# A change to a kernel

A Trainium2 kernel in raw Bass. Each change is traced through the code before it is run; then its result is given, and at the end why.

## The inputs

From the reference program:

~~~python
kernel_name = 'mk_gnn_preln_d4_gnn_r8_104db3'
~~~

The reference program's inputs, by name, type and shape:

~~~text
x: float32 [6250, 128]
src: int32 [106250]
dst: int32 [106250]
edge_weight: float32 [106250]
L0_gnn_Wq: float32 [128, 128]
L0_gnn_bq: float32 [128]
L0_gnn_Wk: float32 [128, 128]
L0_gnn_bk: float32 [128]
L0_gnn_Wv: float32 [128, 128]
L0_gnn_bv: float32 [128]
L0_gnn_Ws: float32 [128, 128]
L0_gnn_bs: float32 [128]
L0_gnn_Wg: float32 [384, 1]
L0_gnn_bg: float32 [1]
L0_gnn_gamma: float32 [128]
L0_gnn_beta: float32 [128]
L0_gnn_alpha: float32 []
L1_gnn_mlp_w1: float32 [256, 64]
L1_gnn_mlp_b1: float32 [64]
L1_gnn_mlp_w2: float32 [64, 1]
L1_gnn_mlp_b2: float32 [1]
L1_gnn_conv_w: float32 [128, 128]
L1_gnn_conv_b: float32 [128]
L2_gnn_W1: float32 [128, 128]
L2_gnn_b1: float32 [128]
L2_gnn_W2: float32 [128, 128]
L2_gnn_b2: float32 [128]
L3_gnn_W: float32 [4, 128, 32]
L3_gnn_a_l: float32 [4, 32, 1]
L3_gnn_a_r: float32 [4, 32, 1]
L3_gnn_bias: float32 [128]
~~~

## The kernel

This version passes the check below. Parts that the changes do not touch are left out, as marked.

~~~python
import concourse.bass as bass
from concourse import mybir
from contextlib import ExitStack
fp32 = mybir.dt.float32
i32 = mybir.dt.int32
ALU = mybir.AluOpType
ACT = mybir.ActivationFunctionType
AX = mybir.AxisListType.X
P = 128
N = 6250
E = 106250
F = 128
H = 4
D = F // H
NB = -(-N // P)
NTAIL = N - (NB - 1) * P
NPAD = NB * P
TB = 8
T = -(-E // (P * 32)) * 32
EP = T * P
BATCHES = T // TB
ROUNDS = BATCHES // 2
ROWS = NPAD + P
GB = 7
GROUPS = NB // GB
CH = 32
CT = T // CH
CE = CT * P
BIG = 1e30
SCALE = 1.0 / float(D) ** 0.5
assert NB % GB == 0 and T % CH == 0 and BATCHES % 2 == 0
class Chain:
    def __init__(self, eng, sem, start=0):
        self.eng, self.sem, self.start, self.n = eng, sem, start, 0
    def link(self, ins):
        self.n += 1
        ins.then_inc(self.sem, 1)
        self.eng.wait_ge(self.sem, self.start + self.n)
class Phase(ExitStack):
    def __init__(self, nc):
        super().__init__()
        self.nc, self.sems = nc, []
    def __exit__(self, *exc):
        if self.sems and exc[0] is None:
            self.nc.clear_and_free_semaphores(self.sems)
            self.nc.all_engine_barrier()
        return super().__exit__(*exc)
def gnn_kernel(nc, a, out):
    ctx = ExitStack()
    def sb(name, shape, dt=fp32, where=None):
        return (where or ctx).enter_context(nc.sbuf_tensor(name, shape, dt))
    def ps(where, name, shape):
        return where.enter_context(nc.psum_tensor(name, shape, fp32))
    def sem(where, name):
        s = nc.alloc_semaphore(name)
        where.sems.append(s)
        return s
    def dram(name, shape):
        return nc.dram_tensor(name, shape, fp32, kind="Internal").ap()
    tab_qv = dram("tab_qv", [ROWS, 2 * F])
    tab_k = dram("tab_k", [ROWS, F])
    tab_a = dram("tab_a", [ROWS, F // 2])
    tab_b = dram("tab_b", [ROWS, F // 2])
    tab_row = dram("tab_row", [ROWS, F])
    tab_wh = dram("tab_wh", [ROWS, F + H])
    tab_er = dram("tab_er", [ROWS, H])
    spill = dram("spill", [P, T, F])
    with ctx:
        x_nat = sb("x_nat", [P, NB, F])
        keep = sb("keep", [P, NB, F])
        acc = sb("acc", [P, 2, ROWS])
        score = sb("score", [P, H * T])
        local = sb("local", [P, T + TB])
        src_idx = sb("src_idx", [P, T], i32)
        base = sb("base", [1, T + TB], i32)
        iota = sb("iota", [P, P])
        ident = sb("ident", [P, P])
        dinv = sb("dinv", [P, 2 * NB])
        w_of = {k: sb("w_" + k, [P, n]) for k, n in (("in", 4 * F), ("gate", 2 * F), ("gcn", F), ("mid", F),
                                                     ("gat", F + 2 * H))}
        b_in = sb("b_in", [P, 4 * F])
        b_gate = sb("b_gate", [P, F])
        wg = sb("wg", [P, 3, F])
        wgs = sb("wgs", [P, 2, F])
        att = sb("att", [P, 2 * H])
        gatT = sb("gatT", [P, F])
        ones = sb("ones", [1, 1])
        row_of = {k: sb("r_" + k, [P, F]) for k in ("gamma", "beta", "gcn", "mid", "gat", "out", "mlp")}
        col = sb("col", [P, 3])
        def of_batch(n):
            return score[:].rearrange("p (h t) -> p t h", h=H)[:, bass.ds(n * TB, TB), :]
        def bcast(v, n):
            return bass.AP(tensor=v.tensor, offset=v.offset, ap=[[0, P], [1, n]])
        with Phase(nc) as cx:
            dst_pt = sb("dst_pt", [P, T], i32, cx)
            base_all = sb("base_all", [P, T], i32, cx)
            zero = sb("zero", [P, 2 * F], fp32, cx)
            s_in = sem(cx, "s_in")
            s_zero = sem(cx, "s_zero")
            s_pad = sem(cx, "s_pad")
            s_io = sem(cx, "s_io")
            s_set = sem(cx, "s_set")
            s_ld = sem(cx, "s_ld")
            s_att = sem(cx, "s_att")
            s_gatT = sem(cx, "s_gatT")
            s_gatc = sem(cx, "s_gatc")
            s_wa = sem(cx, "s_wa")
            pW = ps(cx, "pW", [P, 2, F])
            with nc.Block() as block:
                @block.sync
                def _(sp):
                    sp.dma_start(dst_pt[:], a["dst_pt"]).then_inc(s_in, 16)
                    sp.dma_start(base_all[:], bass.AP(tensor=a["dst_pt"].tensor, offset=0, ap=[[0, P], [1, T]])
                                 ).then_inc(s_in, 16)
                    sp.dma_start(src_idx[:], a["src_pt"]).then_inc(s_in, 16)
                    sp.wait_ge(s_zero, 1)
                    sp.dma_start(x_nat[:, 0:NB - 1, :], a["x"][0:(NB - 1) * P, :].rearrange("(b p) f -> p b f", p=P)
                                 ).then_inc(s_in, 16)
                    sp.dma_start(x_nat[0:NTAIL, NB - 1, :], a["x"][(NB - 1) * P:N, :]).then_inc(s_in, 16)
                    loads = [(w_of["in"][:, k * F:(k + 1) * F], a["L0_gnn_W" + c]) for k, c in enumerate("qvks")]
                    loads += [(b_in[:, k * F:(k + 1) * F], bcast(a["L0_gnn_b" + c], F)) for k, c in enumerate("qvks")]
                    loads += [(w_of["gate"][:, 0:F // 2], a["L1_gnn_mlp_w1"][0:F, :]),
                              (w_of["gate"][:, F // 2:F], a["L1_gnn_mlp_w1"][F:2 * F, :]),
                              (w_of["gate"][:, F:2 * F], a["L1_gnn_conv_w"]),
                              (b_gate[:, F // 2:F], bcast(a["L1_gnn_mlp_b1"], F // 2)),
                              (wg[:].rearrange("p k f -> p (k f)"), bcast(a["L0_gnn_Wg"], 3 * F)),
                              (col[:, 0:1], bcast(a["L1_gnn_mlp_b2"], 1)), (col[:, 1:2], bcast(a["L0_gnn_bg"], 1)),
                              (col[:, 2:3], bcast(a["L0_gnn_alpha"], 1)),
                              (row_of["mlp"][:, 0:F // 2], bcast(a["L1_gnn_mlp_w2"], F // 2)),
                              (row_of["gamma"][:], bcast(a["L0_gnn_gamma"], F)),
                              (row_of["beta"][:], bcast(a["L0_gnn_beta"], F)),
                              (w_of["gcn"][:], a["L2_gnn_W1"]), (row_of["gcn"][:], bcast(a["L1_gnn_conv_b"], F)),
                              (w_of["mid"][:], a["L2_gnn_W2"]), (row_of["mid"][:], bcast(a["L2_gnn_b1"], F)),
                              (row_of["gat"][:], bcast(a["L2_gnn_b2"], F)),
                              (row_of["out"][:], bcast(a["L3_gnn_bias"], F))]
                    loads += [(w_of["gat"][:, h * D:(h + 1) * D], a["L3_gnn_W"][h]) for h in range(H)]
                    sp.wait_ge(s_zero, 1)
                    for to, of in loads:
                        sp.dma_start(to, of).then_inc(s_ld, 16)
                    for k, name in enumerate(("L3_gnn_a_l", "L3_gnn_a_r")):
                        for h in range(H):
                            sp.dma_start(att[h * D:(h + 1) * D, k * H + h:k * H + h + 1], a[name][h]).then_inc(s_att, 16)
                    tabs = (tab_qv, tab_k, tab_a, tab_b, tab_row, tab_wh, tab_er)
                    for t in tabs:
                        sp.dma_start(t[NPAD:ROWS, :], zero[:, 0:t.shape[1]]).then_inc(s_pad, 16)
                    sp.wait_ge(s_ld, 16 * len(loads))
                    sp.wait_ge(s_att, 16 * 2 * H)
                    sp.wait_ge(s_pad, 16 * len(tabs))
                    sp.wait_ge(s_in, 16 * 5)
                @block.gpsimd
                def _(pool):
                    nc.gpsimd.iota(iota[:], [[1, P]], base=0, channel_multiplier=0,
                                   allow_small_or_imprecise_dtypes=True).then_inc(s_io, 1)
                    nc.gpsimd.memset(ident[:], 0.0).then_inc(s_io, 1)
                    pool.wait_ge(s_io, 2)
                    nc.gpsimd.affine_select(out=ident[:], in_=ident[:], compare_op=ALU.not_equal, fill=1.0,
                                            base=0, pattern=[[-1, P]], channel_multiplier=1).then_inc(s_io, 1)
                @block.vector
                def _(dve):
                    nc.vector.memset(x_nat[:, NB - 1, :], 0.0)
                    nc.vector.memset(att[:], 0.0)
                    nc.vector.memset(b_gate[:], 0.0)
                    nc.vector.memset(zero[:], 0.0).then_inc(s_zero, 1)
                    nc.vector.memset(local[:], 0.0)
                    nc.vector.memset(base[:], 0)
                    nc.vector.memset(ones[:], 1.0).then_inc(s_set, 1)
                    dve.wait_ge(s_in, 16 * 5)
                    dve.wait_ge(s_set, 1)
                    nc.vector.tensor_tensor(local[:, 0:T], dst_pt[:], base_all[:], ALU.subtract)
                    nc.vector.tensor_copy(base[0:1, 0:T], dst_pt[0:1, :])
                    dve.wait_ge(s_ld, 16 * 29)
                    nc.vector.tensor_tensor(wgs[:, 0, :], wg[:, 0, :], wg[:, 2, :], ALU.add)
                    nc.vector.tensor_tensor(wgs[:, 1, :], wg[:, 1, :], wg[:, 2, :], ALU.subtract)
                    dve.wait_ge(s_gatT, 1)
                    nc.vector.tensor_copy(gatT[:], pW[:, 0, :]).then_inc(s_gatc, 1)
                    dve.wait_ge(s_wa, 1)
                    nc.vector.tensor_copy(w_of["gat"][:, F:F + 2 * H], pW[:, 1, 0:2 * H])
                @block.tensor
                def _(pe):
                    pe.wait_ge(s_ld, 16 * 29)
                    pe.wait_ge(s_io, 3)
                    nc.tensor.transpose(pW[:, 0, :], w_of["gat"][:, 0:F], ident[:]).then_inc(s_gatT, 1)
                    pe.wait_ge(s_gatc, 1)
                    pe.wait_ge(s_att, 16 * 2 * H)
                    nc.tensor.matmul(pW[:, 1, 0:2 * H], gatT[:], att[:], start=True, stop=True).then_inc(s_wa, 1)
        def onehot(dst, n):
            return nc.vector.tensor_tensor(dst, iota[:].unsqueeze(1).to_broadcast([P, TB, P]),
                                           local[:, bass.ds(n * TB, TB)].unsqueeze(2).to_broadcast([P, TB, P]),
                                           ALU.is_equal)
        def score_pass(layer):
            table, win = {0: (tab_qv, tab_k), 1: (tab_a, tab_b), 3: (tab_wh, tab_er)}[layer]
            RW, WW = table.shape[1], win.shape[1]
            spills = layer != 1
            v0 = F if layer == 0 else 0
            with Phase(nc) as cx:
                L = f"l{layer}_"
                idx = sb(L + "idx", [P, 2 * TB], i32, cx)
                rows = sb(L + "rows", [P, 2 * TB, RW], fp32, cx)
                hot = sb(L + "hot", [P, 2, TB, P], fp32, cx)
                hotT = sb(L + "hotT", [P, 2, TB, P], fp32, cx)
                winr = sb(L + "winr", [P, 2 * TB, WW], fp32, cx)
                pT = ps(cx, L + "pT", [P, TB, P])
                pK = ps(cx, L + "pK", [P, 2, TB, WW])
                s_rows = [sem(cx, L + f"s_rows{b}") for b in range(2)]
                s_win = [sem(cx, L + f"s_win{b}") for b in range(2)]
                s_spill = [sem(cx, L + f"s_spill{b}") for b in range(2)]
                s_idx = sem(cx, L + "s_idx")
                s_used = sem(cx, L + "s_used")
                s_hot = sem(cx, L + "s_hot")
                s_tr = sem(cx, L + "s_tr")
                s_hotT = sem(cx, L + "s_hotT")
                s_dst = sem(cx, L + "s_dst")
                s_chain = sem(cx, L + "s_chain")
                s_ew = sem(cx, L + "s_ew")
                if layer == 1:
                    pre = sb(L + "pre", [P, 2, TB, WW], fp32, cx)
                    act = sb(L + "act", [P, 2, TB, WW], fp32, cx)
                    logit = sb(L + "logit", [P, 2, TB], fp32, cx)
                    lo = sb(L + "lo", [P, 2, TB, P], fp32, cx)
                    hi = sb(L + "hi", [P, 2, TB, 2 * NB], fp32, cx)
                    dst_i = sb(L + "dst_i", [P, T], i32, cx)
                    dst_d = sb(L + "dst_d", [P, T], i32, cx)
                    dlo, dhi = acc[:, 0, 0:T], acc[:, 1, 0:T]
                    zer = sb(L + "zer", [P, P], fp32, cx)
                    pD = ps(cx, L + "pD", [P, 2 * NB])
                    s_dl = sem(cx, L + "s_dl")
                    s_pre = s_used
                    s_act = sem(cx, L + "s_act")
                    s_logit = sem(cx, L + "s_logit")
                    s_edge = sem(cx, L + "s_edge")
                    s_hi = sem(cx, L + "s_hi")
                    s_count = sem(cx, L + "s_count")
                    s_deg = sem(cx, L + "s_deg")
                    s_dend = sem(cx, L + "s_dend")
                    s_sqrt = sem(cx, L + "s_sqrt")
                    s_zer = sem(cx, L + "s_zer")
                if layer == 0:
                    prod = sb(L + "prod", [P, 2, TB, F], fp32, cx)
                if layer == 3:
                    lin = sb(L + "lin", [P, 2, TB, H], fp32, cx)
                    lnw = sb(L + "lnw", [P, T], fp32, cx)
                    s_lin = sem(cx, L + "s_lin")
                    s_lnc = sem(cx, L + "s_lnc")
                    s_lnw = sem(cx, L + "s_lnw")
                with nc.Block() as block:
                    @block.sync
                    def _(sp):
                        if layer == 1:
                            sp.dma_start(dst_i[:], a["dst_pt"]).then_inc(s_dl, 16)
                            sp.sem_inc(s_deg, 2)
                        if layer == 3:
                            sp.dma_start(lnw[:], a["ew_pt"]).then_inc(s_ew, 16)
                        sp.sem_inc(s_dst, 2)
                        for b in range(2):
                            sp.sem_inc(s_spill[b], 16)
                        regs = [sp.alloc_register(L + f"win{u}") for u in range(TB)]
                        def load_windows(n, b):
                            sp.load(regs, base[0:1, bass.ds(n * TB, TB)])
                            sp.wait_ge(s_dst, n + 1)
                            for u in range(TB):
                                at = sp.snap(regs[u], min_val=0, max_val=N)
                                sp.dma_start(winr[:, b * TB + u, :], win[bass.ds(at, P), :]).then_inc(s_win[b], 16)
                        def store_values(n, b, i):
                            sp.wait_ge(s_rows[b], i * (16 * TB) + 16 * TB)
                            sp.dma_start(spill[:, bass.ds(n * TB, TB), :], rows[:, b * TB:(b + 1) * TB, v0:v0 + F]
                                         ).then_inc(s_spill[b], 16)
                        load_windows(0, 0)
                        with sp.Fori(0, ROUNDS) as i:
                            for b in range(2):
                                load_windows(i * 2 + b + 1, 1 - b)
                                if spills:
                                    store_values(i * 2 + b, b, i)
                        if spills:
                            for b in range(2):
                                sp.wait_ge(s_spill[b], 16 * (ROUNDS + 1))
                        sp.wait_ge(s_win[0], 16 * TB * (ROUNDS + 1))
                    @block.gpsimd
                    def _(pool):
                        pool.sem_inc(s_used, 2)
                        with pool.Fori(0, ROUNDS) as i:
                            for b in range(2):
                                pool.wait_ge(s_used, i * 2 + b + 1)
                                if spills:
                                    pool.wait_ge(s_spill[b], i * 16 + 16)
                                nc.gpsimd.tensor_copy(idx[:, b * TB:(b + 1) * TB],
                                                      src_idx[:, bass.ds((i * 2 + b) * TB, TB)]).then_inc(s_idx, 1)
                                pool.wait_ge(s_idx, 1)
                                pool.wait_ge(s_idx, i * 2 + b + 1)
                                for u in range(b * TB, (b + 1) * TB):
                                    nc.gpsimd.indirect_dma_start(
                                        rows[:, u, :], None, table,
                                        bass.IndirectOffsetOnAxis(idx[:, u:u + 1], 0)).then_inc(s_rows[b], 16)
                    @block.tensor
                    def _(pe):
                        def turn(n, b):
                            pe.wait_ge(s_hot, n + 1)
                            for u in range(TB):
                                last = nc.tensor.transpose(pT[:, u, :], hot[:, b, u, :], ident[:])
                            last.then_inc(s_tr, 1)
                        if layer == 1:
                            pe.wait_ge(s_zer, 1)
                            nc.tensor.matmul(pD[:], zer[:], zer[:, 0:2 * NB], start=True, stop=False)
                        def spread(n, b, i):
                            pe.wait_ge(s_win[b], i * (16 * TB) + 16 * TB)
                            pe.wait_ge(s_used, n + 1)
                            for u in range(TB):
                                last = nc.tensor.matmul(pK[:, b, u, :], hotT[:, b, u, :], winr[:, b * TB + u, :],
                                                        start=True, stop=True)
                            last.then_inc(s_dst, 1)
                        def degrees(n, b):
                            pe.wait_ge(s_hi, n + 1)
                            for u in range(TB):
                                last = nc.tensor.matmul(pD[:], lo[:, b, u, :], hi[:, b, u, :], start=False, stop=False)
                            last.then_inc(s_deg, 1)
                        def step(n, b, i):
                            pe.wait_ge(s_hotT, n + 1)
                            turn(n + 1, 1 - b)
                            spread(n, b, i)
                        turn(0, 0)
                        step(0, 0, 0)
                        with pe.Fori(0, ROUNDS - 1) as i:
                            step(i * 2 + 1, 1, i)
                            if layer == 1:
                                degrees(i * 2, 0)
                            step(i * 2 + 2, 0, i + 1)
                            if layer == 1:
                                degrees(i * 2 + 1, 1)
                        step(BATCHES - 1, 1, ROUNDS - 1)
                        if layer == 1:
                            degrees(BATCHES - 2, 0)
                            degrees(BATCHES - 1, 1)
                            nc.tensor.matmul(pD[:], zer[:], zer[:, 0:2 * NB], start=False, stop=True
                                             ).then_inc(s_dend, 1)
                    @block.scalar
                    def _(act_e):
                        def copy_turned(n, b):
                            act_e.wait_ge(s_tr, n + 1)
                            act_e.wait_ge(s_dst, n + 1)
                            nc.scalar.activation(hotT[:, b, 0:4, :], pT[:, 0:4, :], ACT.Copy)
                            nc.scalar.activation(hotT[:, b, 4:8, :], pT[:, 4:8, :], ACT.Copy).then_inc(s_hotT, 1)
                        if layer == 3:
                            act_e.wait_ge(s_lnc, 1)
                            nc.scalar.activation(lnw[:], lnw[:], ACT.Ln).then_inc(s_lnw, 1)
                        copy_turned(0, 0)
                        with act_e.Fori(0, ROUNDS) as i:
                            for b in range(2):
                                n = i * 2 + b
                                copy_turned(n + 1, 1 - b)
                                if layer == 1:
                                    act_e.wait_ge(s_pre, n + 3)
                                    nc.scalar.activation(act[:, b], pre[:, b], ACT.Gelu).then_inc(s_act, 1)
                                    act_e.wait_ge(s_logit, n + 1)
                                    nc.scalar.activation(score[:, bass.ds(n * TB, TB)], logit[:, b], ACT.Sigmoid,
                                                         bias=col[:, 0:1]).then_inc(s_edge, 1)
                        if layer == 1:
                            act_e.wait_ge(s_dend, 2)
                            nc.scalar.activation(dinv[:], dinv[:], ACT.Sqrt).then_inc(s_sqrt, 1)
                    @block.vector
                    def _(dve):
                        if layer == 1:
                            nc.vector.memset(zer[:], 0.0).then_inc(s_zer, 1)
                            dve.wait_ge(s_dl, 16)
                            pc = Chain(dve, s_ew)
                            pc.link(nc.vector.tensor_scalar(dst_d[:], dst_i[:], P - 1, None, ALU.bitwise_and))
                            pc.link(nc.vector.tensor_copy(dlo, dst_d[:]))
                            pc.link(nc.vector.tensor_scalar(dst_d[:], dst_i[:], 7, None, ALU.logical_shift_right))
                            pc.link(nc.vector.tensor_copy(dhi, dst_d[:]))
                        if layer == 3:
                            dve.wait_ge(s_ew, 16)
                            nc.vector.tensor_scalar(lnw[:], lnw[:], 1e-8, None, ALU.max).then_inc(s_lnc, 1)
                            dve.wait_ge(s_lnw, 1)
                        onehot(hot[:, 0], 0).then_inc(s_hot, 1)
                        def meet(n, b, i):
                            rb = rows[:, b * TB:(b + 1) * TB, :]
                            dve.wait_ge(s_dst, n + 2)
                            onehot(hot[:, 1 - b], n + 1).then_inc(s_hot, 1)
                            dve.wait_ge(s_dst, n + 3)
                            dve.wait_ge(s_rows[b], i * (16 * TB) + 16 * TB)
                            if layer == 0:
                                for g in range(2):
                                    nc.vector.tensor_tensor(prod[:, b, 4 * g:4 * g + 4, :], rb[:, 4 * g:4 * g + 4, 0:F],
                                                            pK[:, b, 4 * g:4 * g + 4, :], ALU.mult).then_inc(s_chain, 1)
                                dve.wait_ge(s_chain, 2)
                                dve.wait_ge(s_chain, n * 2 + 2)
                                nc.vector.tensor_reduce(
                                    of_batch(n), prod[:, b].rearrange("p t (h d) -> p t h d", d=D), AX, ALU.add
                                ).then_inc(s_used, 1)
                            if layer == 1:
                                nc.vector.tensor_tensor(pre[:, b], rb, pK[:, b], ALU.add).then_inc(s_pre, 1)
                            if layer == 3:
                                nc.vector.tensor_tensor(lin[:, b], rb[:, :, F:F + H], pK[:, b], ALU.add
                                                        ).then_inc(s_chain, 1)
                                dve.wait_ge(s_chain, n * 2 + 1)
                                nc.vector.scalar_tensor_tensor(lin[:, b], lin[:, b], 0.2, lin[:, b],
                                                               ALU.mult, ALU.max).then_inc(s_chain, 1)
                                dve.wait_ge(s_chain, n * 2 + 2)
                                nc.vector.tensor_tensor(
                                    of_batch(n), lin[:, b],
                                    lnw[:, bass.ds(n * TB, TB)].unsqueeze(2).to_broadcast([P, TB, H]), ALU.add
                                ).then_inc(s_used, 1)
                        def mlp_out(n, b):
                            dve.wait_ge(s_act, n + 1)
                            nc.vector.tensor_tensor(act[:, b], act[:, b],
                                                    row_of["mlp"][:, 0:WW].unsqueeze(1).to_broadcast([P, TB, WW]), ALU.mult
                                                    ).then_inc(s_chain, 1)
                            dve.wait_ge(s_chain, n + 1)
                            nc.vector.tensor_reduce(logit[:, b], act[:, b], AX, ALU.add).then_inc(s_logit, 1)
                        def degree_operands(n, b):
                            dve.wait_ge(s_deg, n + 1)
                            nc.vector.tensor_tensor(
                                lo[:, b], iota[:].unsqueeze(1).to_broadcast([P, TB, P]),
                                dlo[:, bass.ds(n * TB, TB)].unsqueeze(2).to_broadcast([P, TB, P]), ALU.is_equal)
                            nc.vector.tensor_tensor(
                                hi[:, b, :, NB:2 * NB], iota[:, 0:NB].unsqueeze(1).to_broadcast([P, TB, NB]),
                                dhi[:, bass.ds(n * TB, TB)].unsqueeze(2).to_broadcast([P, TB, NB]),
                                ALU.is_equal).then_inc(s_count, 1)
                            dve.wait_ge(s_edge, n + 1)
                            dve.wait_ge(s_count, n + 1)
                            nc.vector.tensor_tensor(
                                hi[:, b, :, 0:NB], hi[:, b, :, NB:2 * NB],
                                score[:, bass.ds(n * TB, TB)].unsqueeze(2).to_broadcast([P, TB, NB]),
                                ALU.mult).then_inc(s_hi, 1)
                        if layer == 1:
                            meet(0, 0, 0)
                            mlp_out(0, 0)
                            with dve.Fori(0, ROUNDS - 1) as i:
                                meet(i * 2 + 1, 1, i)
                                degree_operands(i * 2, 0)
                                mlp_out(i * 2 + 1, 1)
                                meet(i * 2 + 2, 0, i + 1)
                                degree_operands(i * 2 + 1, 1)
                                mlp_out(i * 2 + 2, 0)
                            meet(BATCHES - 1, 1, ROUNDS - 1)
                            degree_operands(BATCHES - 2, 0)
                            mlp_out(BATCHES - 1, 1)
                            degree_operands(BATCHES - 1, 1)
                        else:
                            with dve.Fori(0, ROUNDS) as i:
                                for b in range(2):
                                    meet(i * 2 + b, b, i)
                        if layer == 1:
                            dve.wait_ge(s_dend, 1)
                            nc.vector.tensor_scalar(dinv[:], pD[:], 1.0, None, ALU.add).then_inc(s_dend, 1)
                            dve.wait_ge(s_sqrt, 1)
                            nc.vector.reciprocal(dinv[:], dinv[:])
        def softmax(layer):
            scale, eps = (SCALE, 0.0) if layer == 0 else (1.0, 1e-8)
            with Phase(nc) as cx:
                L = f"x{layer}_"
                dchunk = sb(L + "dchunk", [P, CE + 2], i32, cx)
                room = acc[:].rearrange("p k n -> p (k n)")
                same = room[:, 0:CE + 1]
                brk = room[:, CE + 1:2 * CE + 2]
                lg = sb(L + "lg", [P, CE], fp32, cx)
                fw = room[:, 2 * CE + 2:3 * CE + 2]
                bw = sb(L + "bw", [P, CE], fp32, cx)
                whole = sb(L + "whole", [P, 2], fp32, cx)
                rowg = sb(L + "rowg", [1, 2, P], fp32, cx)
                rowp = sb(L + "rowp", [1, 2, P], fp32, cx)
                carry = sb(L + "carry", [1, 4, P + 1], fp32, cx)
                init = sb(L + "init", [P, 4], fp32, cx)
                pB = ps(cx, L + "pB", [P, CT, P])
                pR = ps(cx, L + "pR", [P, 4 * P])
                s_dc = sem(cx, L + "s_dc")
                s_turn = sem(cx, L + "s_turn")
                s_lg = sem(cx, L + "s_lg")
                s_whole = sem(cx, L + "s_whole")
                s_rowg = sem(cx, L + "s_rowg")
                s_end = sem(cx, L + "s_end")
                s_row = sem(cx, L + "s_row")
                s_car = sem(cx, L + "s_car")
                s_init = sem(cx, L + "s_init")
                s_c = sem(cx, L + "s_c")
                s_exp = sem(cx, L + "s_exp")
                s_diff = sem(cx, L + "s_diff")
                s_w = sem(cx, L + "s_w")
                s_back = sem(cx, L + "s_back")
                by_chunk = score[:].rearrange("p (q j) -> p j q", j=CT)
                ends = [(fw, CE - 1), (bw, 0), (fw, CE - 1), (bw, 0)]
                with nc.Block() as block:
                    @block.sync
                    def _(sp):
                        for h in range(H):
                            sp.dma_start(dchunk[h * CH:(h + 1) * CH, :],
                                         bass.AP(tensor=a["dst_line"].tensor, offset=0, ap=[[CE, CH], [1, CE + 2]])
                                         ).then_inc(s_dc, 16)
                        sp.wait_ge(s_dc, 16 * H)
                    @block.tensor
                    def _(pe):
                        for j in range(CT):
                            last = nc.tensor.transpose(pB[:, j, :], by_chunk[:, j], ident[:])
                        last.then_inc(s_turn, 1)
                        pe.wait_ge(s_whole, 1)
                        for k in range(2):
                            last = nc.tensor.matmul(pR[0:1, k * P:(k + 1) * P], whole[:, k:k + 1], ident[:],
                                                    start=True, stop=True)
                        last.then_inc(s_rowg, 1)
                        for k, (buf, at) in enumerate(ends):
                            pe.wait_ge(s_end, k + 1)
                            nc.tensor.matmul(pR[0:1, 2 * P:3 * P], buf[:, at:at + 1], ident[:], start=True, stop=True
                                             ).then_inc(s_row, 1)
                            pe.wait_ge(s_car, k + 1)
                            o = k % 2
                            nc.tensor.matmul(pR[:, 3 * P:3 * P + 1], carry[0:1, k, o:o + P], ones[:],
                                             start=True, stop=True).then_inc(s_init, 1)
                        pe.wait_ge(s_w, 1)
                        for j in range(CT):
                            last = nc.tensor.transpose(pB[:, j, :], lg[:, j * P:(j + 1) * P], ident[:])
                        last.then_inc(s_back, 1)
                    @block.scalar
                    def _(act_e):
                        act_e.wait_ge(s_turn, 1)
                        for j in range(0, CT, 4):
                            m = min(4, CT - j)
                            last = nc.scalar.activation(lg[:, j * P:(j + m) * P].rearrange("p (j e) -> p j e", e=P),
                                                        pB[:, j:j + m, :], ACT.Copy)
                        last.then_inc(s_lg, 1)
                        act_e.wait_ge(s_diff, 1)
                        nc.scalar.activation(lg[:], lg[:], ACT.Exp, scale=scale).then_inc(s_exp, 1)
                        act_e.wait_ge(s_back, 1)
                        for j in range(0, CT, 4):
                            m = min(4, CT - j)
                            nc.scalar.activation(by_chunk[:, j:j + m], pB[:, j:j + m, :], ACT.Copy)
                    @block.vector
                    def _(dve):
                        c = Chain(dve, s_c)
                        dve.wait_ge(s_dc, 16 * H)
                        c.link(nc.vector.tensor_tensor(same, dchunk[:, 0:CE + 1], dchunk[:, 1:CE + 2], ALU.is_equal))
                        nc.vector.tensor_reduce(whole[:, 0:1], same[:, 0:CE], AX, ALU.min)
                        nc.vector.tensor_reduce(whole[:, 1:2], same[:, 1:CE + 1], AX, ALU.min).then_inc(s_whole, 1)
                        nc.vector.tensor_scalar(brk, same, 1.0, BIG, ALU.subtract, ALU.mult)
                        nc.vector.memset(carry[:], -BIG)
                        dve.wait_ge(s_rowg, 1)
                        c.link(nc.vector.tensor_copy(rowg[:].rearrange("p k n -> p (k n)"), pR[0:1, 0:2 * P]))
                        c.link(nc.vector.tensor_scalar(rowp[:], rowg[:], 1.0, BIG, ALU.subtract, ALU.mult))
                        c.link(nc.vector.memset(carry[:, 2, :], 0.0))
                        def segment_scan(k, out, data, marks, rows_, op0, op1, start):
                            back = k % 2
                            m = marks[:, 1:CE + 1] if back else marks[:, 0:CE]
                            rev = (lambda ap: ap[:, ::-1]) if back else (lambda ap: ap)
                            nc.vector.tensor_tensor_scan(rev(out), rev(m), rev(data), start, op0, op1
                                                         ).then_inc(s_end, 1)
                            dve.wait_ge(s_row, k + 1)
                            row = pR[0:1, 2 * P:3 * P]
                            to = carry[:, k, 0:P] if back else carry[:, k, 1:P + 1]
                            nc.vector.tensor_tensor_scan(rev(to), rev(rows_[:, back, :]), rev(row), start, op0, op1
                                                         ).then_inc(s_car, 1)
                            dve.wait_ge(s_init, k + 1)
                            c.link(nc.vector.tensor_copy(init[:, k:k + 1], pR[:, 3 * P:3 * P + 1]))
                            c.link(nc.vector.tensor_tensor_scan(rev(out), rev(m), rev(data), init[:, k:k + 1],
                                                                op0, op1))
                        dve.wait_ge(s_lg, 1)
                        segment_scan(0, fw, lg[:], brk, rowp, ALU.add, ALU.max, -BIG)
                        segment_scan(1, bw[:], fw, brk, rowp, ALU.add, ALU.max, -BIG)
                        nc.vector.tensor_tensor(lg[:], lg[:], bw[:], ALU.subtract).then_inc(s_diff, 1)
                        dve.wait_ge(s_exp, 1)
                        segment_scan(2, fw, lg[:], same, rowg, ALU.mult, ALU.add, 0.0)
                        segment_scan(3, bw[:], fw, brk, rowp, ALU.add, ALU.max, -BIG)
                        if eps:
                            c.link(nc.vector.tensor_scalar(bw[:], bw[:], eps, None, ALU.add))
                        c.link(nc.vector.reciprocal(bw[:], bw[:]))
                        nc.vector.tensor_tensor(lg[:], lg[:], bw[:], ALU.mult).then_inc(s_w, 1)
        def aggregate(name, weights, gather):
            with Phase(nc) as cx:
                L = name + "_"
# ... lines 566 to 568 left out
                wrow = sb(L + "wrow", [P, 2 * TB, F], fp32, cx) if weights else rows
                pA = ps(cx, L + "pA", [P, 2, TB, P])
                s_rows = [sem(cx, L + f"s_rows{b}") for b in range(2)]
                s_idx = sem(cx, L + "s_idx")
# ... lines 573 to 586 left out
                with nc.Block() as block:
                    @block.gpsimd
                    def _(pool):
                        pool.sem_inc(s_wrow, 2)
                        if not gather:
                            with pool.Fori(0, ROUNDS) as i:
                                for b in range(2):
                                    pool.wait_ge(s_sum, i * 2 + b + 1)
                                    pool.wait_ge(s_rows[b], 16)
                                    pool.wait_ge(s_rows[b], i * 16 + 16)
                                    weigh(nc.gpsimd, i * 2 + b, b).then_inc(s_wrow, 1)
                        if gather:
                            with pool.Fori(0, ROUNDS) as i:
                                for b in range(2):
                                    pool.wait_ge(s_free, i * 2 + b + 1)
                                    nc.gpsimd.tensor_copy(idx[:, b * TB:(b + 1) * TB],
                                                          src_idx[:, bass.ds((i * 2 + b) * TB, TB)]).then_inc(s_idx, 1)
                                    pool.wait_ge(s_idx, 1)
                                    pool.wait_ge(s_idx, i * 2 + b + 1)
                                    for u in range(b * TB, (b + 1) * TB):
                                        nc.gpsimd.indirect_dma_start(
                                            rows[:, u, :], None, tab_row,
                                            bass.IndirectOffsetOnAxis(idx[:, u:u + 1], 0)).then_inc(s_rows[b], 16)
                    @block.sync
                    def _(sp):
                        if not gather:
                            with sp.Fori(0, ROUNDS) as i:
                                for b in range(2):
                                    sp.wait_ge(s_free, i * 2 + b + 1)
                                    sp.dma_start(rows[:, b * TB:(b + 1) * TB, :],
                                                 spill[:, bass.ds((i * 2 + b) * TB, TB), :]).then_inc(s_rows[b], 16)
                    per_batch = 16 * TB if gather else 16
                    @block.tensor
                    def _(pe):
                        with pe.Fori(0, ROUNDS) as i:
                            for b in range(2):
                                n = i * 2 + b
                                pe.wait_ge(s_hot, n + 1)
                                if weights:
                                    pe.wait_ge(s_wrow, n + 3)
                                else:
                                    pe.wait_ge(s_rows[b], i * per_batch + per_batch)
                                for u in range(TB):
                                    last = nc.tensor.matmul(pA[:, b, u, :], wrow[:, b * TB + u, :], hot[:, b, u, :],
                                                            start=True, stop=True)
                                last.then_inc(s_sum, 1)
                    @block.vector
                    def _(dve):
                        regs = [dve.alloc_register(L + f"at{u}") for u in range(TB)]
                        def prepare(n, b, i):
                            dve.wait_ge(s_sum, n + 1)
                            onehot(hot[:, b], n).then_inc(s_hot, 1)
                            if weights and gather:
                                dve.wait_ge(s_rows[b], i * per_batch + per_batch)
                                weigh(nc.vector, n, b).then_inc(s_wrow, 1)
                        def add_windows(n, b):
                            dve.load(regs, base[0:1, bass.ds(n * TB, TB)])
                            dve.wait_ge(s_sum, n + 3)
                            for u in range(TB):
                                at = dve.snap(regs[u], min_val=0, max_val=N)
                                dve.wait_ge(s_add, n * TB + u + 1)
                                nc.vector.tensor_tensor(acc[:, u % 2, bass.ds(at, P)], acc[:, u % 2, bass.ds(at, P)],
                                                        pA[:, b, u, :], ALU.add).then_inc(s_add, 1)
                        dve.sem_inc(s_sum, 2)
                        nc.vector.memset(acc[:], 0.0).then_inc(s_add, 2)
                        prepare(0, 0, 0)
                        with dve.Fori(0, ROUNDS - 1) as i:
                            prepare(i * 2 + 1, 1, i)
                            add_windows(i * 2, 0)
                            prepare(i * 2 + 2, 0, i + 1)
                            add_windows(i * 2 + 1, 1)
                        prepare(BATCHES - 1, 1, ROUNDS - 1)
                        add_windows(BATCHES - 2, 0)
                        add_windows(BATCHES - 1, 1)
        def node_phase(kind):
# ... lines 662 to 666 left out
            SW = {"in": 3 * F, "gate": F, "gat": F + 2 * H}.get(kind, 1)
            RING = 4
            with Phase(nc) as cx:
                L = kind + "_"
# ... lines 671 to 683 left out
                slab = sb(L + "slab", [P, 2, GB, SW], fp32, cx)
                pA = ps(cx, L + "pA", [P, 8, P])
                pH = ps(cx, L + "pH", [P, 8, P])
                pG = ps(cx, L + "pG", [P, RING, 4 * F])
                s_c = sem(cx, L + "s_c")
                s_stage = sem(cx, L + "s_stage")
# ... lines 690 to 705 left out
                def rows_of(table, g, c0, c1):
                    return table[0:NPAD, c0:c1].rearrange("(b p) c -> p b c", p=P)[:, bass.ds(g * GB, GB), :]
# ... lines 708 to 711 left out
                def groups(eng, body):
                    with eng.Fori(0, (GROUPS - 3) // 2) as i:
                        for b in range(2):
                            body(i * 2 + b, b, i)
                    for g in range(GROUPS - 3, GROUPS):
                        body(g, g % 2, g // 2)
                def there(g, n=0):
                    return not isinstance(g, int) or g + n < GROUPS
                assert GROUPS % 2 == 1
                with nc.Block() as block:
                    @block.sync
                    def _(sp):
                        sp.sem_inc(s_st[0], 16)
                        sp.sem_inc(s_st[1], 16)
                        sp.sem_inc(s_ht, 2)
                        sp.sem_inc(s_hT, 1)
                        sp.sem_inc(s_mm, GB)
                        sp.sem_inc(s_sums, 1)
                        sp.sem_inc(s_read, 1)
                        sp.sem_inc(s_ev, RING)
                        def store(g, b, i):
                            if kind == "out":
                                sp.wait_ge(s_x, g + 1)
                                if there(g, 1):
                                    sp.dma_start(out[0:(NB - 1) * P, :].rearrange("(b p) f -> p b f", p=P)
                                                 [:, bass.ds(g * GB, GB), :],
                                                 x_nat[:, bass.ds(g * GB, GB), :]).then_inc(s_st[b], 16)
                                else:
                                    sp.dma_start(out[g * GB * P:(NB - 1) * P, :].rearrange("(b p) f -> p b f", p=P),
                                                 x_nat[:, g * GB:NB - 1, :]).then_inc(s_st[b], 16)
                                    sp.dma_start(out[(NB - 1) * P:N, :], x_nat[0:NTAIL, NB - 1, :]
                                                 ).then_inc(s_st[1 - b], 16)
                                return
                            sp.wait_ge(s_ev, g * GB + GB + RING)
                            for table, c0, c1, at in stores:
                                of = slab[:, b, :, at:at + c1 - c0] if slabbed else keep[:, bass.ds(g * GB, GB), :]
                                sp.dma_start(rows_of(table, g, c0, c1), of).then_inc(s_st[b], 16)
                        groups(sp, store)
                        m = max(len(stores), 1)
                        sp.wait_ge(s_st[0], 16 + 16 * m * (GROUPS + 1) // 2)
                        sp.wait_ge(s_st[1], 16 + 16 * m * (GROUPS // 2) + (16 if kind == "out" else 0))
                    @block.gpsimd
                    def _(pool):
                        if kind == "gate":
                            def skip_part(g, b, i):
                                pool.wait_ge(s_read, 1)
                                pool.wait_ge(s_read, g + 1)
                                nc.gpsimd.tensor_tensor(gskip[:, b], keep[:, bass.ds(g * GB, GB), :],
                                                        wgs[:, 0, :].unsqueeze(1).to_broadcast([P, GB, F]), ALU.mult
                                                        ).then_inc(s_skip, 1)
                            groups(pool, skip_part)
                    @block.scalar
                    def _(ae):
                        def stage(g):
                            if sums:
                                ae.wait_ge(s_sums, g + 1)
                                nc.scalar.activation(accs[:], acc[:, :, bass.ds(g * (GB * P), GB * P)], ACT.Copy
                                                     ).then_inc(s_stage, 1)
                        def normalise(to, of, k, which, func):
                            b, m = which
                            rs, nb = rss[:, b, m], nbs[:, b, m]
                            ae.wait_ge(s_var, k)
                            nc.scalar.activation(rs, rs, ACT.Sqrt).then_inc(s_std, 1)
                            ae.wait_ge(s_nb, k)
                            for u in range(GB):
                                last = nc.scalar.activation(to[:, u, :], of[:, u, :], func, scale=rs[:, u:u + 1],
                                                            bias=nb[:, u:u + 1])
                            return last
                        def first(g, b):
                            if kind == "gate":
                                ae.wait_ge(s_z, g + 1)
                                nc.scalar.activation(z[:, 1, :], z[:, 0, :], ACT.Sigmoid, bias=col[:, 1:2]
                                                     ).then_inc(s_gate, 1)
                                normalise(tm2, tmp, g * norms + 1, (b, 0), ACT.Identity).then_inc(s_n1, 1)
                            if norms:
                                ae.wait_ge(s_ht, g + 1)
                                normalise(hb[:, b], xin[:, b], g * norms + norms, (b, 1), ACT.Relu).then_inc(s_h, 1)
                        def second(g, b, i):
                            if cols:
                                ae.wait_ge(s_ht, g + 3)
                                ae.wait_ge(s_mm, g * GB + GB)
                                nc.scalar.activation(hT[:, 0:4 * P].rearrange("p (u n) -> p u n", n=P),
                                                     pH[:, 0:4, :], ACT.Copy)
                                nc.scalar.activation(hT[:, 4 * P:GB * P].rearrange("p (u n) -> p u n", n=P),
                                                     pH[:, 4:GB, :], ACT.Copy).then_inc(s_hT, 1)
                            if there(g, 2):
                                stage(g + 2)
                            if there(g, 1):
                                first(g + 1, 1 - b)
                        stage(0)
                        first(0, 0)
                        stage(1)
                        groups(ae, second)
                    @block.tensor
                    def _(pe):
                        def turn_sums(g):
                            pe.wait_ge(s_stage, g + 1)
                            pe.wait_ge(s_read, g + 1)
                            for u in range(GB):
                                for k in range(2):
                                    last = nc.tensor.matmul(pA[:, u, :], accs[:, k, u * P:(u + 1) * P], ident[:],
                                                            start=k == 0, stop=k == 1 and own is None)
                                if own is not None:
                                    last = nc.tensor.matmul(pA[:, u, :], ident[:],
                                                            own[:, bass.ds(g * GB + u, 1), :].rearrange("p b f -> p (b f)"),
                                                            start=False, stop=True)
                            last.then_inc(s_sums, 1)
                        def second(g, b, i):
                            if sums and there(g, 1):
                                turn_sums(g + 1)
                            if not cols:
                                return
                            pe.wait_ge(s_h, g + 1)
                            pe.wait_ge(s_hT, g + 1)
                            for u in range(GB):
                                last = nc.tensor.transpose(pH[:, u, :], hb[:, b, u, :], ident[:])
                            last.then_inc(s_ht, 1)
                            pe.wait_ge(s_hT, g + 2)
                            for u in range(GB):
                                pe.wait_ge(s_ev, g * GB + (RING if u < RING else u + 1))
                                nc.tensor.matmul(pG[:, u % RING, 0:cols], hT[:, u * P:(u + 1) * P], w_of[kind][:],
                                                 start=True, stop=True).then_inc(s_mm, 1)
                        if sums:
                            turn_sums(0)
                        groups(pe, second)
                    @block.vector
                    def _(dve):
                        steps = {"in": 3, "gate": 14, "gcn": 4, "mid": 0, "gat": 5, "out": 0}[kind]
                        def over_blocks(v):
                            return v.unsqueeze(1).to_broadcast([P, GB, F])
# ... lines 842 to 856 left out
                        def first(g, b):
# ... lines 858 to 867 left out
                            if kind == "gate":
# ... lines 869 to 883 left out
                                c.link(nc.vector.tensor_scalar(tmp[:], tm2[:], 0.0, col[:, 2:3], ALU.min, ALU.mult))
                                c.link(nc.vector.scalar_tensor_tensor(tmp[:], tm2[:], 0.0, tmp[:], ALU.max, ALU.add))
                            if kind in ("gcn", "mid", "gat"):
                                to = hb[:, b] if kind == "mid" else tmp[:]
# ... lines 888 to 894 left out
                                if kind == "mid":
                                    dve.wait_ge(s_read, g + 2)
                                    dve.sem_inc(s_h, 1)
                                    return
                                dve.wait_ge(s_read, g + 2)
                                if kind == "gat":
                                    c.link(nc.vector.scalar_tensor_tensor(tmp[:], tmp[:], 0.1, tmp[:], ALU.mult, ALU.max))
                            if kind == "out":
                                nc.vector.tensor_tensor(xi, agg, over_blocks(row_of["out"][:]), ALU.add).then_inc(s_x, 1)
                                dve.wait_ge(s_x, g + 1)
                                dve.sem_inc(s_read, 1)
                                return
                            if kind != "in":
# ... lines 908 to 943 left out
                    def _(dve):
                        nc.vector.tensor_tensor(keep[:], keep[:], dinv[:, 0:NB].unsqueeze(2).to_broadcast([P, NB, F]),
                                                ALU.mult).then_inc(s_sc, 1)
                    @block.sync
                    def _(sp):
                        sp.wait_ge(s_sc, 1)
                        sp.dma_start(tab_row[0:NPAD, :].rearrange("(b p) f -> p b f", p=P), keep[:]).then_inc(s_tb, 16)
                        sp.wait_ge(s_tb, 16)
# ... lines 952 to 968 left out
_WEIGHTS = ['L0_gnn_Wq', 'L0_gnn_bq', 'L0_gnn_Wk', 'L0_gnn_bk', 'L0_gnn_Wv', 'L0_gnn_bv', 'L0_gnn_Ws', 'L0_gnn_bs',
# ... lines 970 to 972 left out
def kernel(**inputs):
# ... lines 974 to 977 left out
    def by_tile(v, fill):
        line = _np.full(EP, fill, v.dtype)
        line[:E] = v
        return _np.ascontiguousarray(line.reshape(T, P).T)
# ... lines 982 to 991 left out
    args = {n: nc.dram_tensor("in_" + n, v.shape, _mybir.dt.from_np(v.dtype), kind="ExternalInput").ap()
            for n, v in arrays.items()}
    out = nc.dram_tensor("out_0", (N, F), _mybir.dt.float32, kind="ExternalOutput").ap()
# ... lines 995 to 998 left out
~~~

## The check

Each version is built for the chip and then run in the instruction-level simulator with its race detector on. The run must end, and the outputs must be finite and agree with the reference within bounds. A version can fail by a data race, a semaphore race, a deadlock, NaN or inf, wrong values, a read of memory that it has not written, or a refusal by the build. The simulator fills memory that was never written with NaN and refuses most reads of bytes that still belong to an earlier tile. The race detector takes semaphore waits and drains, with what follows from them, as order. Queue order serves between TensorE's matmuls and transposes, except in the row-tile case below; on another engine it does not order a compute instruction's write after an earlier compute instruction's read, whatever the distance. It also counts as data races, when nothing orders them, two engines on one PSUM bank and 32-partition quadrant, reads included; two matmuls from different row tiles of one tiling mode into one bank and quadrant; and two Pool instructions in which different Q7 cores both read or both write the same 16 partitions, the cores being counted from each operand's start partition. A wait on an engine's compute instruction covers its earlier compute instructions. Most reads of SBUF or PSUM bytes last written under another tensor's name are refused, padding included.

## Change 1, to the kernel above

~~~diff
--- before.py
+++ after.py
@@ -314,8 +314,8 @@
                             last.then_inc(s_deg, 1)
                         def step(n, b, i):
                             pe.wait_ge(s_hotT, n + 1)
+                            spread(n, b, i)
                             turn(n + 1, 1 - b)
-                            spread(n, b, i)
                         turn(0, 0)
                         step(0, 0, 0)
                         with pe.Fori(0, ROUNDS - 1) as i:
@@ -334,7 +334,7 @@
                     @block.scalar
                     def _(act_e):
                         def copy_turned(n, b):
-                            act_e.wait_ge(s_tr, n + 1)
+                            act_e.wait_ge(s_tr, n + 2)
                             act_e.wait_ge(s_dst, n + 1)
                             nc.scalar.activation(hotT[:, b, 0:4, :], pT[:, 0:4, :], ACT.Copy)
                             nc.scalar.activation(hotT[:, b, 4:8, :], pT[:, 4:8, :], ACT.Copy).then_inc(s_hotT, 1)
@@ -369,10 +369,11 @@
                             dve.wait_ge(s_ew, 16)
                             nc.vector.tensor_scalar(lnw[:], lnw[:], 1e-8, None, ALU.max).then_inc(s_lnc, 1)
                             dve.wait_ge(s_lnw, 1)
+                        dve.sem_inc(s_tr, 1)
                         onehot(hot[:, 0], 0).then_inc(s_hot, 1)
                         def meet(n, b, i):
                             rb = rows[:, b * TB:(b + 1) * TB, :]
-                            dve.wait_ge(s_dst, n + 2)
+                            dve.wait_ge(s_tr, n + 1)
                             onehot(hot[:, 1 - b], n + 1).then_inc(s_hot, 1)
                             dve.wait_ge(s_dst, n + 3)
                             dve.wait_ge(s_rows[b], i * (16 * TB) + 16 * TB)
~~~

### Trace

1. The diff, hunk by hunk.
 - `step` on PE: `spread(n, b, i)` (reads `hotT`, `winr`; writes `pK[:, b]`; increments `s_dst`) moves ahead of `turn(n + 1, 1 - b)` (waits `s_hot`; writes `pT`; increments `s_tr`).
 - `copy_turned` on ACT: the `s_tr` wait goes from n+1 to n+2.
 - DVE gains `dve.sem_inc(s_tr, 1)` before the first `onehot`.
 - `meet` on DVE: the wait before `onehot(hot[:, 1 - b], n + 1)` goes from `s_dst` n+2 to `s_tr` n+1.
 All apply in layers 0, 1 and 3.

2. Values of `s_tr`. DVE gives 1, and each `turn(k)` adds one, so completion of `turn(k)` makes k+2. `copy_turned(0)` waits 2, which is `turn(0)`; `copy_turned(7)` waits 9, which is `turn(7)`; the last, `copy_turned(BATCHES)`, waits BATCHES+2, which is the extra `turn(BATCHES)` of the last step. The constants agree.

3. Can two increments race on `s_tr`? `turn(0)` waits `s_hot` 1, given by the `onehot` issued after the `sem_inc`, so the PE increments follow DVE's. `meet(0)` waits 1, met by DVE's own increment. Closed by `pe.wait_ge(s_hot, n + 1)`.

4. Is `hot` overwritten too early? `meet(n)` rewrites `hot[:, 1-b]`, last read by `turn(n-1)`. `s_tr` n+1 is exactly that completion: `meet(2)` waits 3, `turn(1)` gives 3. The weaker wait covers this buffer.

5. Is `pT` or `hotT` overwritten early? `turn(n+1)` writes `pT` after `s_hotT` n+1, so `copy_turned(n)` has read it. `copy_turned(n+1)` writes `hotT[:, 1-b]` after `s_dst` n+2; `s_dst` starts at 2 and `spread(k)` makes k+3, so n+2 is `spread(n-1)`, the last reader. Both close.

6. Does the new order hang? First trip: `copy_turned(0)` gives `s_hotT` 1; `spread(0)` needs `s_used` 1 (Pool gave 2) and windows 0; `turn(1)` needs `s_hot` 2, from `meet(0)` before its `s_dst` 3 wait. Middle: `spread(5)` needs `s_used` 6, which is `meet(3)` complete; `turn(6)` needs `onehot(6)` from `meet(5)`, which needs `turn(4)`. In layer 1 `degrees(0)` follows `step(1)`, and `degree_operands(0)` follows `meet(1)`, whose `s_dst` 4 comes from `spread(1)`. Last: `turn(BATCHES)` needs the `onehot` in `meet(BATCHES-1)`, which `local`'s extra TB columns allow. No cycle appears. `load_windows(m)` waits `s_dst` m+1, which is `spread(m-2)`, so `winr` is safe too.

7. What did the old order of `turn` and `spread` give? Before, `spread(n)` came behind `turn(n+1)`, which waits `s_hot` n+2, the `onehot` in `meet(n)`. That DVE instruction stands behind all of `meet(n-1)`, its read of `pK[:, 1-b]` included, so the wait covered that read. Now the only `s_hot` value seen before `spread(n)` is n+1, set in `meet(n-1)` ahead of its `pK` read.

8. Do the other waits of `spread(n)` cover that read? `s_used` n+1 is 2 plus n-1 increments: meets 0 to n-2 only. `s_hotT` n+1 comes from ACT, which waited `s_tr` n+2 and `s_dst` n+1, neither behind `meet(n-1)`'s read. In layer 3 ACT waits on nothing later from DVE. `s_win[b]` for batch n comes from SP after `s_dst` n+1; `store_values` waits only gather DMAs. None covers it.

9. Do the two halves of `pK` share a bank? Shape `[P, 2, TB, WW]` fp32. Layer 0, WW=128: 4096 bytes per half, two banks each. Layer 1, WW=64: 2048 bytes per half, one bank each, behind a 4096-byte `pT`. Different banks there. Layer 3, WW=H=4: 128 bytes per half, 256 in all, so both halves sit in one bank over all four quadrants.

10. Layer 3, n=1: `spread(1)` writes `pK[:, 1]` with `s_used` at 2, already given by Pool. DVE in `meet(0)` passes `s_dst` 3 and reads `pK[:, 0]` in `nc.vector.tensor_tensor(lin[:, b], rb[:, :, F:F + H], pK[:, b], ALU.add)`. Nothing orders the two. The Trainium skill's PSUM page says a TensorE write and a VectorE read on one bank and quadrant collide even at disjoint columns. The same holds at n=5: `s_used` 6 stands for `meet(3)`, while `meet(4)` may be reading.

11. Forecast: the semaphore arithmetic and the SBUF buffers hold, and layers 0 and 1 keep their halves in separate banks. The fault is the lost order between `spread(n)` and `meet(n-1)`'s read of the shared `pK` bank in layer 3, missing from the wait graph on every schedule. The expected first failure is a data race there.

Verdict before the run: it fails with a data race (chance of passing: 5 in 100).

### Result

The version failed with a data race.

~~~text
PsumBankConflict: PSUM bank conflict (core 0): PE WRITE(l3_pK) and the earlier DVE READ(l3_pK) both use PSUM bank 2, partitions 0-31, and nothing orders them: the earlier instruction is DVE instruction #6331 and engine PE is only synchronized with DVE instructions through #6330.
Prior Instruction I-9472 : DVE TensorTensor wait:S[l3_s_rows0]>=R[DVE_tmp_9469] out=[dt.float32@l3_lin_set:[[64, 128], [1, 32]]] in=[dt.float32@l3_rows_set+128:[[2112, 128], [132, 8], [1, 4]], dt.float32@l3_pK_set:[[64, 128], [1, 32]]] op=AluOpType.add  update:S[l3_s_chain]++1
Current Instruction I-9340 :  PE Matmult wait:S[l3_s_used]>=R[PE_tmp_9331] out=[dt.float32@l3_pK_set+32:[[64, 128], [1, 4]]] in=[dt.float32@l3_winr_set+32:[[64, 128], [1, 4]], dt.float32@l3_hotT_set+1024:[[2048, 128], [1, 128]]] start_tensor_calc=True stop_tensor_calc=True tile_size=(128, 128) tile_position=(0, 0) 
~~~

## Trying a fix

Steps 9 and 10 found it: in `l3_pK`, bank 2, `spread` writes offset 32 while DVE #6331, the `l3_lin` add, reads the other half, and PE is synchronized only through #6330. Giving each half its own bank removes the conflict and keeps the new order.

~~~diff
--- before.py
+++ after.py
@@ -201,5 +201,5 @@
                 winr = sb(L + "winr", [P, 2 * TB, WW], fp32, cx)
                 pT = ps(cx, L + "pT", [P, TB, P])
-                pK = ps(cx, L + "pK", [P, 2, TB, WW])
+                pK = ps(cx, L + "pK", [P, 2, TB, max(WW, 64)])[:, :, :, 0:WW]
                 s_rows = [sem(cx, L + f"s_rows{b}") for b in range(2)]
                 s_win = [sem(cx, L + f"s_win{b}") for b in range(2)]
~~~

In layer 3 each half now spans 2048 bytes, so the halves use banks 2 and 3, four banks in all with `pT`. Reuse of one half stays ordered: `s_used` at n+1 covers `meet(n-2)`. Layers 0 and 1 keep their sizes, and the failing run had reached layer 3. The unused columns are never read. The remaining risk is the sliced PSUM view or a later hidden fault; both look small. Chance of passing: 94 in 100.

The patched version passed the check.

The run confirms that separate banks for the `pK` halves suffice in the check; the patched version was not run on a chip. The patch cures the fault, adds no wait and keeps the whole change. It gives up PSUM space: the layer 3 tile grows from 256 to 4096 bytes per partition, mostly unread columns. The single hunk alters the layout in layer 3 only, and the printed code shows no other place to mend.

## Why change 1 failed

The Trainium skill's PSUM page decides the case: a TensorE write and a VectorE read in one bank and quadrant collide even at disjoint columns, with status 1004 and mostly wrong read data. Before the change, the `s_hot` n+2 wait in `turn(n + 1, 1 - b)` stood ahead of `spread(n, b, i)` and kept the two apart. A chip would be harmed whenever they overlap in time (not run).

The trace in hindsight. The forecast was right, and by the right cause. Steps 7 to 10 decided it, and they hold. Recounting `s_tr` (k+2 after `turn(k)`), `s_dst` (k+3 after `spread(k)`) and the bank sizes gives the values written.

The result confirms the layer 3 pair and its direction. The patched version passes with the reorder and the `s_tr` counts unchanged, so it supports steps 2 to 6 within the check. None of the deciding steps rested on left-out lines.

To carry over. When a matmul group moves ahead of a wait in a double-buffered PSUM scheme, check which accesses to the other half that wait had covered, and work out per layer whether the two halves share a 2 KiB bank in the same 32-partition quadrant.
